# A change to a kernel

A Trainium2 kernel in Tile for eight cores. Each change is traced through the code before it is run; then its result is given, and at the end why.

## The inputs

From the reference program:

~~~python
kernel_name = 'mk_xattn_seq_d1_seqx_r4_cb2d96'
~~~

The reference program's inputs, by name, type and shape, before any split over the cores:

~~~text
x: bfloat16 [16, 512, 256]
ctx_1024: bfloat16 [16, 1601, 256]
L0_xattn_Wq: bfloat16 [256, 256]
L0_xattn_bq: bfloat16 [256]
L0_xattn_Wk: bfloat16 [256, 256]
L0_xattn_bk: bfloat16 [256]
L0_xattn_Wv: bfloat16 [256, 256]
L0_xattn_bv: bfloat16 [256]
L0_xattn_Wo: bfloat16 [256, 256]
L0_xattn_bo: bfloat16 [256]
L0_xattn_W1: bfloat16 [256, 1024]
L0_xattn_b1: bfloat16 [1024]
L0_xattn_W2: bfloat16 [1024, 256]
L0_xattn_b2: bfloat16 [256]
L0_xattn_ln_q_g: bfloat16 [256]
L0_xattn_ln_q_b: bfloat16 [256]
L0_xattn_ln_ff_g: bfloat16 [256]
L0_xattn_ln_ff_b: bfloat16 [256]
~~~

## The kernel

This version passes the check below. Lines that stand in the diff are not repeated here, as marked.

~~~python
from concourse import mybir
import concourse.bass as bass
from concourse.masks import make_identity
# ... lines 4 to 16 stand in the diff
def kernel(tc, ins, outs):
    nc = tc.nc
    out = outs[0]
    x_d, c_d = ins["x"], ins["ctx_1024"]
# ... lines 21 to 157 stand in the diff
                nc.tensor.matmul(p[:], lhsT=WqP[:, c, g].rearrange("p j e -> p (j e)"), rhs=xnT[b][:, c, :],
# ... lines 159 to 323 stand in the diff
            rec = wp.tile([128, 16], FP, name="rec")
# ... lines 325 to 345 stand in the diff
~~~

## The check

Each version is built for the chip and then run in the instruction-level simulator with its race detector on. The run must end, and the outputs must be finite and agree with the reference within bounds. A version can fail by a data race, a semaphore race, a deadlock, NaN or inf, wrong values, a read of memory that it has not written, or a refusal by the build. The simulator fills memory that was never written with NaN and refuses most reads of bytes that still belong to an earlier tile. Tile gives a tile its slot at its first write; tiles of one tag take their slots in the order in which the code first writes them, while other ready work may be reordered; a deadlock over slots is found when the kernel is built.

## Change 1, to the kernel above

~~~diff
--- before.py
+++ after.py
@@ -4,13 +4,16 @@
 from concourse.kernels.custom_comms.mesh import tile_mesh_allgather_device
 AF = mybir.ActivationFunctionType
 OP = mybir.AluOpType
+AX = mybir.AxisListType
 FP = mybir.dt.float32
 BF = mybir.dt.bfloat16
+U32 = mybir.dt.uint32
 ET = mybir.EngineType
 NB, LQ, D, LK, H, FF = 2, 512, 256, 1601, 16, 1024
-NT = 13
-TAIL = LK - 12 * 128
+NT = 12
+K0, K1 = 1536, 1600
 EPS = 1e-5
+ONE2 = 0x3F803F80
 def input_shard_spec():
     ax = ("core_a", "core_b", "hbm")
     return {"x": (ax, None, None), "ctx_1024": (ax, None, None)}
@@ -21,137 +24,116 @@
     W = {k[len("L0_xattn_"):]: v for k, v in ins.items() if k.startswith("L0_xattn_")}
     const = tc.sbuf_pool(name="const", bufs=1)
     work = tc.sbuf_pool(name="work", bufs=2)
-    ptp = tc.sbuf_pool(name="ptp", bufs=5)
+    ptp = tc.sbuf_pool(name="ptp", bufs=4)
     ps = tc.psum_pool(name="ps", bufs=1)
     with const as cp, work as wp, ptp as pp, ps as psp, tc.manual_schedule(
-        engines={ET.PE, ET.Activation}
+        engines={ET.PE, ET.Activation, ET.DVE}
     ):
-        def S_tile(dt=FP):
-            return psp.tile([128, 1536 if dt == FP else 3072], dt, name="S", tag="S", bufs=2)
+        def S_tile():
+            return psp.tile([128, 3, 512], FP, name="S", tag="S", bufs=2)
         def M_tile(shape, dt=FP):
             return psp.tile(shape, dt, name="M", tag="M")
-        xs, cs = [], []
-        for b in range(NB):
-            xs.append(cp.tile([128, 4, 256], BF, name=f"x{b}"))
-            cs.append(cp.tile([128, NT, 256], BF, name=f"c{b}"))
+        xs = [cp.tile([128, 4, 256], BF, name=f"x{b}") for b in range(NB)]
+        cs = [cp.tile([128, NT + 1, 256], BF, name=f"c{b}") for b in range(NB)]
         def load_x(b, eng):
             eng.dma_start(out=xs[b][:], in_=x_d[b].rearrange("(p t) d -> p t d", t=4))
         def load_c(b, eng, part):
             if part < 4:
                 eng.dma_start(
                     out=cs[b][:, 3 * part:3 * part + 3, :],
-                    in_=c_d[b, 0:1536, :].rearrange("(p i) d -> p i d", i=12)[:, 3 * part:3 * part + 3, :],
+                    in_=c_d[b, 0:K0, :].rearrange("(p i) d -> p i d", i=NT)[:, 3 * part:3 * part + 3, :],
                 )
             else:
-                eng.dma_start(out=cs[b][0:TAIL, 12, :], in_=c_d[b, 1536:LK, :])
+                eng.dma_start(out=cs[b][0:LK - K0, NT, :], in_=c_d[b, K0:LK, :])
         wraw = {}
         def load_w(nm, eng):
             t = cp.tile([128, 2, 256], BF, name=f"{nm}_raw")
             eng.dma_start(out=t[:], in_=W[nm].rearrange("(c p) n -> p c n", p=128))
             wraw[nm] = t
         load_x(0, nc.sync)
+        load_w("Wq", nc.scalar)
+        load_c(0, nc.sync, 0)
         load_w("Wk", nc.scalar)
-        load_c(0, nc.sync, 0)
-        load_w("Wq", nc.scalar)
-        load_c(0, nc.sync, 1)
-        rows = cp.tile([24, 128], BF, name="rows")
-        nc.gpsimd.memset(rows[:], 0.0)
+        rowsA = cp.tile([12, 128], BF, name="rowsA")
+        rowsB = cp.tile([14, 128], BF, name="rowsB")
+        nc.gpsimd.memset(rowsA[:], 0.0)
         ident = cp.tile([128, 128], BF, name="ident")
         make_identity(nc, ident[:])
-        rv = rows[:].rearrange("r (j e) -> r j e", e=32)
+        half = cp.tile([128, 4], FP, name="half")
+        nc.gpsimd.memset(half[:], -0.5)
+        WqP = cp.tile([128, 2, 4, 4, 32], BF, name="WqP")
+        WqR = cp.tile([128, 2, 4, 4, 32], BF, name="WqR")
+        WkP = cp.tile([128, 2, 4, 4, 32], BF, name="WkP")
+        for t in (WkP, WqR, WqP):
+            nc.gpsimd.memset(t[:].bitcast(U32), 0)
+        rv = rowsA[:].rearrange("r (j e) -> r j e", e=32)
+        nc.scalar.dma_start(out=rv[4:8, :, 0:16], in_=W["bk"].rearrange("(g j e) -> g j e", g=4, e=16))
+        nc.scalar.dma_start(out=rowsA[8:10, :], in_=W["ln_q_g"].rearrange("(c p) -> c p", p=128))
+        nc.scalar.dma_start(out=rowsA[10:12, :], in_=W["ln_q_b"].rearrange("(c p) -> c p", p=128))
         nc.scalar.dma_start(out=rv[0:4, :, 0:16], in_=W["bq"].rearrange("(g j e) -> g j e", g=4, e=16))
-        nc.scalar.dma_start(out=rv[4:8, :, 0:16], in_=W["bk"].rearrange("(g j e) -> g j e", g=4, e=16))
-        for k, nm in enumerate(["ln_q_g", "ln_q_b", "ln_ff_g", "ln_ff_b", "bv"]):
-            nc.scalar.dma_start(out=rows[8 + 2 * k:10 + 2 * k, :], in_=W[nm].rearrange("(c p) -> c p", p=128))
-        load_c(0, nc.sync, 2)
-        load_c(0, nc.sync, 3)
-        load_c(0, nc.sync, 4)
+        for part in (1, 2, 3, 4):
+            load_c(0, nc.sync, part)
         load_w("Wv", nc.sync)
         load_x(1, nc.sync)
+        for k, nm in enumerate(["ln_ff_g", "ln_ff_b", "bv"]):
+            nc.sync.dma_start(out=rowsB[2 * k:2 * k + 2, :], in_=W[nm].rearrange("(c p) -> c p", p=128))
+        nc.sync.dma_start(out=rowsB[6:14, :], in_=W["b1"].rearrange("(c p) -> c p", p=128))
         for part in range(5):
             load_c(1, nc.sync, part)
         WoP = cp.tile([128, 4, 256], BF, name="WoP")
-        nc.gpsimd.memset(WoP[:], 0.0)
-        for j in range(4):
-            nc.sync.dma_start(
-                out=WoP[32 * j:32 * j + 16, :, :],
-                in_=W["Wo"].rearrange("(g j e) n -> j e g n", g=4, e=16)[j],
-            )
-        load_w("Wo", nc.sync)
         W1 = cp.tile([128, 2, 1024], BF, name="W1")
-        nc.sync.dma_start(out=W1[:], in_=W["W1"].rearrange("(c p) n -> p c n", p=128))
         W2 = cp.tile([128, 8, 256], BF, name="W2")
-        nc.sync.dma_start(out=W2[:], in_=W["W2"].rearrange("(c p) n -> p c n", p=128))
-        b1r = cp.tile([1, 1024], BF, name="b1r")
-        nc.sync.dma_start(out=b1r[:], in_=W["b1"].rearrange("(o n) -> o n", o=1))
         b2r = cp.tile([1, 256], BF, name="b2r")
-        nc.sync.dma_start(out=b2r[:], in_=W["b2"].rearrange("(o n) -> o n", o=1))
         bor = cp.tile([1, 256], BF, name="bor")
-        nc.sync.dma_start(out=bor[:], in_=W["bo"].rearrange("(o n) -> o n", o=1))
-        half = cp.tile([128, 4], FP, name="half")
-        nc.gpsimd.memset(half[:], -0.5)
-        ones_r = cp.tile([1, 512], BF, name="ones_r")
-        nc.gpsimd.memset(ones_r[:], 1.0)
-        WqP = cp.tile([128, 2, 4, 4, 32], BF, name="WqP")
-        WkP = cp.tile([128, 2, 4, 4, 32], BF, name="WkP")
-        nc.gpsimd.memset(WqP[:], 0.0)
-        nc.gpsimd.memset(WkP[:], 0.0)
-        Va = []
-        for b in range(NB):
-            t = cp.tile([128, NT, H, 32], BF, name=f"V{b}")
-            nc.gpsimd.memset(t[:], 1.0)
-            Va.append(t)
-        cps = M_tile([128, 24], BF)
-        nc.tensor.transpose(cps[:], rows[:], ident[0:24, 0:24])
-        cols = cp.tile([128, 24], FP, name="cols")
-        nc.vector.tensor_copy(cols[:], cps[:])
-        colsb = cp.tile([128, 24], BF, name="colsb")
-        nc.vector.tensor_copy(colsb[:], cps[:])
-        gq, bqc, gf = cols[:, 8:10], colsb[:, 10:12], cols[:, 12:14]
-        bfc, bvc = colsb[:, 14:16], colsb[:, 16:18]
-        def head_view(nm, c):
-            return wraw[nm][:, c, :].rearrange("p (g j e) -> p g j e", g=4, e=16)
-        for c in range(2):
-            nc.vector.tensor_copy(WkP[:, c, :, :, 0:16], head_view("Wk", c))
-        for c in range(2):
-            nc.vector.tensor_copy(WqP[:, c, :, :, 0:16], head_view("Wq", c))
-        qb_ps = M_tile([128, 4])
-        for g in range(4):
-            for c in range(2):
-                nc.tensor.matmul(qb_ps[:, g:g + 1], lhsT=WqP[:, c, g].rearrange("p j e -> p (j e)"),
-                                 rhs=bqc[:, c:c + 1], start=(c == 0), stop=(c == 1))
-        qb = cp.tile([128, 4], FP, name="qb")
-        nc.vector.tensor_add(qb[:], qb_ps[:], cols[:, 0:4])
-        nc.vector.tensor_scalar_mul(qb[:], qb[:], 0.25)
-        for c in range(2):
-            nc.vector.tensor_scalar(WqP[:, c, :, :, 0:16], head_view("Wq", c), gq[:, c:c + 1], 0.25, OP.mult, OP.mult)
+        def late_loads():
+            nc.gpsimd.memset(WoP[:].bitcast(U32), 0)
+            for j in range(4):
+                nc.sync.dma_start(
+                    out=WoP[32 * j:32 * j + 16, :, :],
+                    in_=W["Wo"].rearrange("(g j e) n -> j e g n", g=4, e=16)[j],
+                )
+            load_w("Wo", nc.sync)
+            nc.sync.dma_start(out=W1[:], in_=W["W1"].rearrange("(c p) n -> p c n", p=128))
+            nc.sync.dma_start(out=W2[:], in_=W["W2"].rearrange("(c p) n -> p c n", p=128))
+            nc.sync.dma_start(out=b2r[:], in_=W["b2"].rearrange("(o n) -> o n", o=1))
+            nc.sync.dma_start(out=bor[:], in_=W["bo"].rearrange("(o n) -> o n", o=1))
         xnT = [None] * NB
         qT = [[None] * 4 for _ in range(NB)]
         kT = [[None] * 4 for _ in range(NB)]
         cT = [None] * NB
-        ctxT = [[None] * 4 for _ in range(NB)]
-        def layer_norm(src, dst, nm):
+        Va = [cp.tile([128, NT + 1, H, 32], BF, name=f"V{b}") for b in range(NB)]
+        V1 = [cp.tile([128, H, 32], BF, name=f"Vl{b}") for b in range(NB)]
+        Kl = [cp.tile([128, 4, 128], BF, name=f"Kl{b}") for b in range(NB)]
+        ctx_at = {}
+        def ln_stats(src, nt):
             st = wp.tile([128, 4, 6], FP, name="st")
             mv = wp.tile([128, 4, 2], FP, name="mv")
-            for t in range(4):
+            for t in range(nt):
                 nc.vector.bn_stats(st[:, t, :], src[:, t, :])
-            for t in range(4):
+            for t in range(nt):
                 nc.vector.bn_aggr(mv[:, t, :], st[:, t, :])
             ve = wp.tile([128, 4], FP, name="ve")
-            nc.vector.tensor_scalar_add(ve[:], mv[:, :, 1], EPS)
+            nc.vector.tensor_scalar_add(ve[:, 0:nt], mv[:, 0:nt, 1], EPS)
             rs = wp.tile([128, 4], FP, name="rs")
-            nc.gpsimd.tensor_tensor(rs[:], ve[:], half[:], OP.pow)
-            for t in range(4):
+            nc.gpsimd.tensor_tensor(rs[:, 0:nt], ve[:, 0:nt], half[:, 0:nt], OP.pow)
+            return mv, rs
+        def ln_apply(src, dst, mv, rs, nt):
+            for t in range(nt):
                 nc.vector.tensor_scalar(dst[:, t, :], src[:, t, :], mv[:, t, 0:1], rs[:, t:t + 1], OP.subtract, OP.mult)
-        def x_norm(b):
-            xn = wp.tile([128, 4, 256], BF, name="xn")
-            layer_norm(xs[b], xn, "q")
-            p = M_tile([128, 2, 512], BF)
-            for t in range(4):
+        def transpose_rows(src, dst, nt, copy):
+            p = M_tile([128, 2, 128 * nt], BF)
+            for t in range(nt):
                 for c in range(2):
-                    nc.tensor.transpose(p[:, c, t * 128:(t + 1) * 128], xn[:, t, c * 128:(c + 1) * 128], ident[:])
+                    nc.tensor.transpose(p[:, c, t * 128:(t + 1) * 128], src[:, t, c * 128:(c + 1) * 128], ident[:])
+            copy(dst, p[:])
+        def x_norm(b, mid=None):
+            xn = wp.tile([128, 4, 256], BF, name="xn", bufs=1)
+            mv, rs = ln_stats(xs[b], 4)
+            if mid:
+                mid()
+            ln_apply(xs[b], xn, mv, rs, 4)
             xnT[b] = cp.tile([128, 2, 512], BF, name=f"xnT{b}")
-            nc.vector.tensor_copy(xnT[b][:], p[:])
+            transpose_rows(xn, xnT[b][:], 4, nc.vector.tensor_copy)
         def q_proj(b, g):
             p = M_tile([128, 512])
             for c in range(2):
@@ -159,165 +141,319 @@
                                  start=(c == 0), stop=(c == 1))
             qT[b][g] = cp.tile([128, 512], BF, name=f"qT{b}_{g}")
             nc.vector.tensor_scalar_add(qT[b][g][:], p[:], qb[:, g:g + 1])
-        def c_tr(b, i0, n, big, eng):
+        def c_tr(b, part, copy):
             if cT[b] is None:
-                cT[b] = cp.tile([128, 2, NT * 128], BF, name=f"cT{b}")
-            w = n * 128 if i0 + n < NT else (n - 1) * 128 + TAIL
-            pt = S_tile(BF) if big else M_tile([128, 1024], BF)
-            p = pt[:, 0:2 * n * 128].rearrange("p (c q) -> p c q", c=2)
+                cT[b] = cp.tile([128, 2, LK + 7], BF, name=f"cT{b}")
+            n, w = (3, 384) if part < 4 else (1, LK - K0)
+            p = M_tile([128, 2, 384], BF)
             for k in range(n):
-                m = TAIL if i0 + k == 12 else 128
+                m = min(128, w)
                 for c in range(2):
-                    nc.tensor.transpose(p[:, c, k * 128:k * 128 + m], cs[b][0:m, i0 + k, c * 128:(c + 1) * 128], ident[0:m, 0:m])
-            o = cT[b][:, :, i0 * 128:i0 * 128 + w]
-            if eng == "a":
-                nc.scalar.copy(o, p[:, :, 0:w])
+                    nc.tensor.transpose(p[:, c, k * 128:k * 128 + m], cs[b][0:m, 3 * part + k, c * 128:(c + 1) * 128], ident[0:m, 0:m])
+            copy(cT[b][:, :, 384 * part:384 * part + w], p[:, :, 0:w])
+        def k_proj(b, g, lo, hi, act=False):
+            if kT[b][g] is None:
+                kT[b][g] = cp.tile([128, LK + 7], BF, name=f"kT{b}_{g}")
+            p = M_tile([128, 512])
+            for c in range(2):
+                nc.tensor.matmul(p[:, 0:hi - lo], lhsT=WkP[:, c, g].rearrange("p j e -> p (j e)"),
+                                 rhs=cT[b][:, c, lo:hi], start=(c == 0), stop=(c == 1))
+            o = kT[b][g][:, lo:hi]
+            if act:
+                nc.scalar.activation(o, p[:, 0:hi - lo], AF.Identity, bias=cols[:, 4 + g:5 + g])
             else:
-                nc.vector.tensor_copy(o, p[:, :, 0:w])
-        def k_proj(b, g, n0, n1, big, eng):
-            if kT[b][g] is None:
-                kT[b][g] = cp.tile([128, NT * 128], BF, name=f"kT{b}_{g}")
-                nc.gpsimd.memset(kT[b][g][:, LK:], 0.0)
-            p = S_tile() if big else M_tile([128, 512])
-            for lo in range(n0, n1, 512):
-                hi = min(lo + 512, n1)
+                nc.vector.tensor_scalar_add(o, p[:, 0:hi - lo], cols[:, 4 + g:5 + g])
+            if hi == LK:
+                nc.vector.tensor_scalar_mul(Kl[b][:, g, :].rearrange("p (j e) -> p j e", e=32)[:, :, g],
+                                            quad[:], kT[b][g][:, K1:LK])
+        def v_proj(b, i):
+            p = M_tile([128, 2, 256])
+            for k in range(2):
                 for c in range(2):
-                    nc.tensor.matmul(p[:, lo - n0:hi - n0], lhsT=WkP[:, c, g].rearrange("p j e -> p (j e)"),
-                                     rhs=cT[b][:, c, lo:hi], start=(c == 0), stop=(c == 1))
-            o = kT[b][g][:, n0:n1]
-            if eng == "a":
-                nc.scalar.activation(o, p[:, 0:n1 - n0], AF.Identity, bias=cols[:, 4 + g:5 + g])
-            else:
-                nc.vector.tensor_scalar_add(o, p[:, 0:n1 - n0], cols[:, 4 + g:5 + g])
-        def v_proj(b, i):
-            n = 2 if i < 12 else 1
+                    nc.tensor.matmul(p[:, k, :], lhsT=cT[b][:, c, (i + k) * 128:(i + k + 1) * 128], rhs=wraw["Wv"][:, c, :],
+                                     start=(c == 0), stop=(c == 1))
+            nc.vector.tensor_copy(Va[b][:, i:i + 2, :, 0:16], p[:].rearrange("p n (h e) -> p n h e", e=16))
+        def v_tail(b):
             p = M_tile([128, 2, 256])
-            m = 128 if i < 12 else TAIL
-            for k in range(n):
+            for r in range(2):
                 for c in range(2):
-                    nc.tensor.matmul(p[0:m, k, :], lhsT=cT[b][:, c, (i + k) * 128:(i + k) * 128 + m], rhs=wraw["Wv"][:, c, :],
+                    nc.tensor.matmul(p[64 * r:64 * r + 64, 0, :], lhsT=cT[b][:, c, K0:K1], rhs=wraw["Wv"][:, c, :],
                                      start=(c == 0), stop=(c == 1))
-            nc.vector.tensor_copy(Va[b][0:m, i:i + n, :, 0:16],
-                                  p[0:m, 0:n, :].rearrange("p n (h e) -> p n h e", e=16))
+            nc.vector.tensor_copy(Va[b][:, NT, :, 0:16], p[:, 0, :].rearrange("p (h e) -> p h e", e=16))
+        def v_last(b):
+            p = M_tile([128, 256])
+            for c in range(2):
+                nc.tensor.matmul(p[:], lhsT=cT[b][:, c, K1:LK].to_broadcast([128, 128]), rhs=wraw["Wv"][:, c, :],
+                                 start=(c == 0), stop=(c == 1))
+            mk = maskh[:].unsqueeze(2)
+            nc.vector.tensor_tensor(V1[b][:, :, 0:16], p[:].rearrange("p (h e) -> p h e", e=16),
+                                    mk.to_broadcast([128, H, 16]), OP.mult)
+            nc.vector.tensor_copy(V1[b][:, :, 16:32], mk.to_broadcast([128, H, 16]))
+        def setup_cols():
+            p = M_tile([128, 14], BF)
+            nc.tensor.transpose(p[:], rowsB[:], ident[0:14, 0:14])
+            nc.vector.tensor_copy(colsB[:], p[:])
+            nc.vector.tensor_copy(colsBb[:], p[:, 0:6])
         def setup_o():
             p = M_tile([1, 256])
             for c in range(2):
-                nc.tensor.matmul(p[:], lhsT=bvc[:, c:c + 1], rhs=wraw["Wo"][:, c, :], start=(c == 0), stop=(c == 1))
+                nc.tensor.matmul(p[:], lhsT=colsBb[:, 4 + c:5 + c], rhs=wraw["Wo"][:, c, :], start=(c == 0), stop=(c == 1))
             r = cp.tile([1, 256], BF, name="bo2")
             nc.vector.tensor_add(r[:], p[:], bor[:])
             nc.sync.dma_start(out=WoP[16:17, 0, :], in_=r[:])
-        b1f = cp.tile([1, 1024], BF, name="b1f")
-        def setup_ff(h):
-            p = M_tile([1, 512])
-            for c in range(2):
-                nc.tensor.matmul(p[:], lhsT=bfc[:, c:c + 1], rhs=W1[:, c, h * 512:(h + 1) * 512], start=(c == 0), stop=(c == 1))
-            nc.vector.tensor_add(b1f[:, h * 512:(h + 1) * 512], p[:], b1r[:, h * 512:(h + 1) * 512])
+        def setup_ff():
+            p = M_tile([128, 8])
+            for f in range(8):
+                for c in range(2):
+                    nc.tensor.matmul(p[:, f:f + 1], lhsT=W1[:, c, f * 128:(f + 1) * 128], rhs=colsBb[:, 2 + c:3 + c],
+                                     start=(c == 0), stop=(c == 1))
+            nc.vector.tensor_add(b1c[:], p[:], colsB[:, 6:14])
         def setup_w():
             for c in range(2):
-                nc.vector.tensor_scalar_mul(W1[:, c, :], W1[:, c, :], gf[:, c:c + 1])
+                nc.vector.tensor_scalar_mul(W1[:, c, :], W1[:, c, :], colsB[:, c:c + 1])
             nc.vector.tensor_scalar_mul(W2[:], W2[:], 0.5)
-        st8 = {}
-        def o_proj(b, tp):
-            if tp == 0:
-                st8["x2", b] = wp.tile([128, 4, 256], FP, name="x2")
-            p = M_tile([128, 2, 256])
-            for k in range(2):
-                t = 2 * tp + k
-                for g in range(4):
-                    nc.tensor.matmul(p[:, k, :], lhsT=ctxT[b][g][:, t * 128:(t + 1) * 128], rhs=WoP[:, g, :],
-                                     start=(g == 0), stop=(g == 3))
-            nc.vector.tensor_add(st8["x2", b][:, 2 * tp:2 * tp + 2, :], p[:], xs[b][:, 2 * tp:2 * tp + 2, :])
-        def ff_norm(b):
-            hn = wp.tile([128, 4, 256], BF, name="hn")
-            layer_norm(st8["x2", b], hn, "f")
-            p = M_tile([128, 2, 512], BF)
-            for t in range(4):
+        class Chunk:
+            def __init__(self, b, t0, nt, ev_tag):
+                self.b, self.t0, self.nt, self.ev_tag = b, t0, nt, ev_tag
+                self.nq = 128 * nt
+            def o_proj(self, h):
+                b, n = self.b, min(2, self.nt)
+                if h == 0:
+                    self.x2 = wp.tile([128, 4, 256], FP, name="x2")
+                p = M_tile([128, 2, 256])
+                for k in range(n):
+                    t = self.t0 + 2 * h + k
+                    for g in range(4):
+                        tile, off = ctx_at[b, g, t]
+                        nc.tensor.matmul(p[:, k, :], lhsT=tile[:, off:off + 128], rhs=WoP[:, g, :],
+                                         start=(g == 0), stop=(g == 3))
+                lo = 2 * h
+                nc.vector.tensor_add(self.x2[:, lo:lo + n, :], p[:, 0:n, :],
+                                     xs[b][:, self.t0 + lo:self.t0 + lo + n, :])
+            def norm(self):
+                self.hn = wp.tile([128, 4, 256], BF, name="hn", bufs=1)
+                mv, rs = ln_stats(self.x2, self.nt)
+                ln_apply(self.x2, self.hn, mv, rs, self.nt)
+            def trans(self):
+                self.hT = wp.tile([128, 2, 512], BF, name="hT", bufs=1)
+                transpose_rows(self.hn, self.hT[:, :, 0:self.nq], self.nt, nc.vector.tensor_copy)
+                self.hb = wp.tile([128, 8 * self.nq], BF, name="hb", bufs=1)
+                self.th = wp.tile([128, 2048], BF, name="th", bufs=1)
+            def ff1(self, f0):
+                nq, n = self.nq, 512 // self.nq
+                p = M_tile([128, n, nq])
+                for k in range(n):
+                    for c in range(2):
+                        nc.tensor.matmul(p[:, k, :], lhsT=W1[:, c, (f0 + k) * 128:(f0 + k + 1) * 128],
+                                         rhs=self.hT[:, c, 0:nq], start=(c == 0), stop=(c == 1))
+                hv = self.hb[:].rearrange("p (f q) -> p f q", f=8)[:, f0:f0 + n, :]
+                if n == 1:
+                    nc.vector.tensor_scalar_add(hv[:, 0, :], p[:, 0, :], b1c[:, f0:f0 + 1])
+                else:
+                    nc.vector.tensor_tensor(hv, p[:], b1c[:, f0:f0 + n].unsqueeze(2).to_broadcast([128, n, nq]), OP.add)
+            def silu(self, lo, hi):
+                th = self.th[:, 0:hi - lo]
+                nc.scalar.activation(th, self.hb[:, lo:hi], AF.Tanh, scale=0.5)
+                nc.vector.scalar_tensor_tensor(self.hb[:, lo:hi], th, 1.0, self.hb[:, lo:hi], OP.add, OP.mult)
+            def ff2(self, h):
+                n = min(2, self.nt)
+                if h == 0:
+                    self.y = wp.tile([128, self.nt, 256], BF, name=f"y{self.nt}", bufs=1 if self.nt > 1 else 2)
+                av = self.hb[:].rearrange("p (f q) -> p f q", f=8)
+                p = M_tile([128, 2, 256])
+                for k in range(n):
+                    t = 2 * h + k
+                    for f in range(8):
+                        nc.tensor.matmul(p[:, k, :], lhsT=av[:, f, t * 128:(t + 1) * 128], rhs=W2[:, f, :],
+                                         start=(f == 0), stop=False)
+                    nc.tensor.matmul(p[:, k, :], lhsT=ones_r[:], rhs=b2r[:], start=False, stop=True)
+                nc.vector.tensor_add(self.y[:, 2 * h:2 * h + n, :], p[:, 0:n, :], self.x2[:, 2 * h:2 * h + n, :])
+            def gather(self):
+                for t in range(0, self.nt, 2):
+                    n = min(2, self.nt - t)
+                    ev = cp.tile([128, 8, n * 256], BF, name="ev", tag="ev", bufs=2)
+                    tile_mesh_allgather_device(tc, ev[:], self.y[:, t:t + n, :].rearrange("p t d -> p (t d)"),
+                                               "R p f -> S p R f", replica_groups=[list(range(8))])
+                    for r in range(8):
+                        nc.sync.dma_start(
+                            out=out[2 * r + self.b].rearrange("(p t) d -> p t d", t=4)[:, self.t0 + t:self.t0 + t + n, :],
+                            in_=ev[:, r, :].rearrange("p (t d) -> p t d", d=256))
+            def pieces(self):
+                nh = (self.nt + 1) // 2
+                l = [lambda h=h: self.o_proj(h) for h in range(nh)] + [self.norm, self.trans]
+                n = 512 // self.nq
+                step = 2048 if self.nq > 128 else 512
+                done = 0
+                for f0 in range(0, 8, n):
+                    l.append(lambda f0=f0: self.ff1(f0))
+                    while (f0 + n) * self.nq >= done + step:
+                        l.append(lambda lo=done, hi=done + step: self.silu(lo, hi))
+                        done += step
+                l += [lambda h=h: self.ff2(h) for h in range(nh)] + [self.gather]
+                return l
+        cols = cp.tile([128, 12], FP, name="cols")
+        colsb = cp.tile([128, 2], BF, name="colsb")
+        colsB = cp.tile([128, 14], FP, name="colsB")
+        colsBb = cp.tile([128, 6], BF, name="colsBb")
+        b1c = cp.tile([128, 8], FP, name="b1c")
+        qb = cp.tile([128, 4], FP, name="qb")
+        quad = cp.tile([128, 4], FP, name="quad")
+        maskh = cp.tile([128, H], FP, name="maskh")
+        orow = cp.tile([128, 1], FP, name="orow")
+        ones_r = cp.tile([1, 128], BF, name="ones_r")
+        iv = ident[:].rearrange("p (j e) -> p j e", e=32)
+        def wview(nm, c):
+            return wraw[nm][:, c, :].rearrange("p (g j e) -> p g j e", g=4, e=16)
+        def mid0():
+            for c in range(2):
+                nc.vector.tensor_copy(WkP[:, c, :, :, 0:16], wview("Wk", c))
+            c_tr(0, 0, nc.scalar.copy)
+            nc.vector.reduce_sum(orow[:], iv[:, :, 16:18], axis=AX.XY)
+            nc.vector.reduce_sum(quad[:], iv[:], axis=AX.X)
+            p = M_tile([128, 12], BF)
+            nc.tensor.transpose(p[:], rowsA[:], ident[0:12, 0:12])
+            nc.vector.tensor_copy(cols[:], p[:])
+            nc.vector.tensor_copy(colsb[:], p[:, 10:12])
+            nc.vector.tensor_scalar_add(cols[:, 4:8], cols[:, 4:8], orow[:])
+            k_proj(0, 0, 0, 384, act=True)
+            for c in range(2):
+                nc.vector.tensor_scalar(WqP[:, c, :, :, 0:16], wview("Wq", c), cols[:, 8 + c:9 + c], 0.25, OP.mult, OP.mult)
+            for c in range(2):
+                nc.vector.tensor_copy(WqR[:, c, :, :, 0:16], wview("Wq", c))
+            p = M_tile([128, 4])
+            for g in range(4):
                 for c in range(2):
-                    nc.tensor.transpose(p[:, c, t * 128:(t + 1) * 128], hn[:, t, c * 128:(c + 1) * 128], ident[:])
-            hT = wp.tile([128, 2, 512], BF, name="hT")
-            nc.vector.tensor_copy(hT[:], p[:])
-            st8["hT", b] = hT
-            st8["act", b] = wp.tile([128, 8, 512], BF, name="act", bufs=1)
-        def ff1(b, f):
-            p = M_tile([128, 512])
-            for c in range(2):
-                nc.tensor.matmul(p[:], lhsT=W1[:, c, f * 128:(f + 1) * 128], rhs=st8["hT", b][:, c, :], start=(c == 0), stop=False)
-            nc.tensor.matmul(p[:], lhsT=b1f[:, f * 128:(f + 1) * 128], rhs=ones_r[:], start=False, stop=True)
-            th = wp.tile([128, 512], BF, name="th")
-            nc.scalar.activation(th[:], p[:], AF.Tanh, scale=0.5)
-            nc.vector.scalar_tensor_tensor(st8["act", b][:, f, :], th[:], 1.0, p[:], OP.add, OP.mult)
-        def ff2(b, tp):
-            if tp == 0:
-                st8["y", b] = cp.tile([128, 4, 256], BF, name=f"y{b}")
-            p = M_tile([128, 2, 256])
-            for k in range(2):
-                t = 2 * tp + k
-                for f in range(8):
-                    nc.tensor.matmul(p[:, k, :], lhsT=st8["act", b][:, f, t * 128:(t + 1) * 128], rhs=W2[:, f, :],
-                                     start=(f == 0), stop=False)
-                nc.tensor.matmul(p[:, k, :], lhsT=ones_r[:, 0:128], rhs=b2r[:], start=False, stop=True)
-            nc.vector.tensor_add(st8["y", b][:, 2 * tp:2 * tp + 2, :], p[:], st8["x2", b][:, 2 * tp:2 * tp + 2, :])
-        def gather(b):
-            ev = cp.tile([128, 8, 1024], BF, name="ev", tag="ev")
-            tile_mesh_allgather_device(tc, ev[:], st8["y", b][:].rearrange("p t d -> p (t d)"), "R p f -> S p R f",
-                                       replica_groups=[list(range(8))])
-            for r in range(8):
-                nc.sync.dma_start(out=out[2 * r + b].rearrange("(p t) d -> p (t d)", t=4), in_=ev[:, r, :])
-        x_norm(0)
+                    nc.tensor.matmul(p[:, g:g + 1], lhsT=WqR[:, c, g].rearrange("p j e -> p (j e)"),
+                                     rhs=colsb[:, c:c + 1], start=(c == 0), stop=(c == 1))
+            nc.vector.tensor_add(qb[:], p[:], cols[:, 0:4])
+            nc.vector.tensor_scalar_mul(qb[:], qb[:], 0.25)
+        x_norm(0, mid0)
         q_proj(0, 0)
-        for k in range(4):
-            c_tr(0, 3 * k, 3 if k < 3 else 4, True, "a" if k % 2 else "v")
-        k_proj(0, 0, 0, 1536, True, "a")
-        k_proj(0, 0, 1536, LK, True, "v")
+        for b in range(NB):
+            nc.gpsimd.memset(Va[b][:, :, :, 16:32].bitcast(U32), ONE2)
+            nc.gpsimd.memset(Kl[b][:].bitcast(U32), 0)
+            if b == 0:
+                nc.gpsimd.memset(ones_r[:], 1.0)
+                nc.gpsimd.tensor_copy(maskh[:].rearrange("p (g j) -> p g j", g=4), iv[:, :, 0:4].rearrange("p j g -> p g j"))
+                late_loads()
         bg = []
+        add = bg.append
+        def ctr(b, part):
+            add(lambda: c_tr(b, part, nc.vector.tensor_copy))
+        def kp(b, g, lo, hi):
+            add(lambda: k_proj(b, g, lo, hi))
+        def vp(b, i):
+            add(lambda: v_proj(b, i))
+        def qk_all(b, g):
+            add(lambda: q_proj(b, g))
+            kp(b, g, 1152, LK)
+            for lo in (0, 384, 768):
+                kp(b, g, lo, lo + 384)
+        vp(0, 0)
+        ctr(0, 1)
+        kp(0, 0, 384, 768)
+        vp(0, 2)
+        ctr(0, 2)
+        kp(0, 0, 768, 1152)
+        vp(0, 4)
+        ctr(0, 3)
+        vp(0, 6)
+        ctr(0, 4)
+        kp(0, 0, 1152, LK)
+        vp(0, 8)
+        vp(0, 10)
+        add(lambda: v_tail(0))
+        add(lambda: v_last(0))
+        qk_all(0, 1)
+        add(lambda: setup_cols())
+        qk_all(0, 2)
+        add(lambda: x_norm(1))
+        qk_all(0, 3)
+        for part in range(5):
+            ctr(1, part)
+        add(setup_o)
+        add(setup_ff)
+        add(setup_w)
         for i in range(0, NT, 2):
-            bg.append(lambda i=i: v_proj(0, i))
-        def qk_bg(b, g):
-            bg.append(lambda: q_proj(b, g))
-            for n0 in range(0, LK, 512):
-                bg.append(lambda n0=n0: k_proj(b, g, n0, min(n0 + 512, LK), False, "v"))
-        for g in range(1, 4):
-            qk_bg(0, g)
-        bg.append(setup_o)
-        bg.append(lambda: setup_ff(0))
-        bg.append(lambda: setup_ff(1))
-        bg.append(setup_w)
-        bg.append(lambda: x_norm(1))
-        for i in range(0, NT, 4):
-            bg.append(lambda i=i: c_tr(1, i, min(4, NT - i), False, "v"))
-        for i in range(0, NT, 2):
-            bg.append(lambda i=i: v_proj(1, i))
+            vp(1, i)
+        add(lambda: v_tail(1))
+        add(lambda: v_last(1))
         for g in range(4):
-            qk_bg(1, g)
-        def finalize_bg(b):
-            l = [lambda: o_proj(b, 0), lambda: o_proj(b, 1), lambda: ff_norm(b)]
-            l += [lambda f=f: ff1(b, f) for f in range(8)]
-            l += [lambda: ff2(b, 0), lambda: ff2(b, 1), lambda: gather(b)]
-            return l
-        seq = [(b, g, i, j) for b in range(NB) for g in range(4) for i in range(NT) for j in range(4)]
-        units = [seq[k:k + 3] for k in range(0, len(seq), 3)]
+            qk_all(1, g)
         O = {}
-        def emit_qk(u):
-            s = S_tile()
-            for k, (b, g, i, j) in enumerate(u):
-                m = 128
-                nc.tensor.matmul(s[0:m, k * 512:(k + 1) * 512], lhsT=kT[b][g][32 * j:32 * j + 32, i * 128:i * 128 + m],
-                                 rhs=qT[b][g][32 * j:32 * j + 32, :], start=True, stop=True)
-            pt = pp.tile([128, 1536], BF, name="pt")
-            m = 128
-            nc.scalar.activation(pt[0:m, 0:512 * len(u)], s[0:m, 0:512 * len(u)], AF.Exp)
-            return pt
-        def emit_pv(u, pt):
-            for k, (b, g, i, j) in enumerate(u):
-                m = 128 if i < 12 else TAIL
-                if i == 0 and j == 0:
-                    O[b, g] = psp.tile([128, 512], FP, name="O", tag="O")
-                nc.tensor.matmul(O[b, g][32 * j:32 * j + 32, :], lhsT=Va[b][0:m, i, 4 * g + j, :],
-                                 rhs=pt[0:m, k * 512:(k + 1) * 512], start=(i == 0), stop=(i == 12))
-                if i == 12 and j == 3:
-                    fin(b, g)
-        def fin(b, g):
-            o = O[b, g]
+        class Pass:
+            def __init__(self, b, gs, q0, nq, tails, last=None):
+                self.b, self.gs, self.q0, self.nq = b, gs, q0, nq
+                self.tails = tails
+                self.last = last
+                self.started = set()
+            def out_tile(self):
+                if not hasattr(self, "o"):
+                    self.o = psp.tile([128, 512], FP, name="O", tag="O")
+                return self.o
+            def pv(self, lhsT, rhs, j, k, stop):
+                o = self.out_tile()
+                st = j not in self.started
+                self.started.add(j)
+                nc.tensor.matmul(o[32 * j:32 * j + 32, k * self.nq:(k + 1) * self.nq], lhsT=lhsT, rhs=rhs,
+                                 start=st, stop=stop, skip_group_check=True)
+        def full_job(P, i, j):
+            def qk(s):
+                for k, g in enumerate(P.gs):
+                    nc.tensor.matmul(s[:, k * P.nq:(k + 1) * P.nq], lhsT=kT[P.b][g][32 * j:32 * j + 32, i * 128:(i + 1) * 128],
+                                     rhs=qT[P.b][g][32 * j:32 * j + 32, P.q0:P.q0 + P.nq], start=True, stop=True,
+                                     skip_group_check=True)
+            def pv(pt):
+                for k, g in enumerate(P.gs):
+                    P.pv(Va[P.b][:, i, 4 * g + j, :], pt[:, k * P.nq:(k + 1) * P.nq], j, k, False)
+            return qk, pv
+        tail_pt = {}
+        def tail_units(P):
+            np_ = len(P.tails)
+            w = np_ * P.nq
+            def job(j):
+                def qk(s):
+                    for k, pr in enumerate(P.tails):
+                        for r, g in enumerate(pr):
+                            nc.tensor.matmul(s[64 * r:64 * r + 64, k * P.nq:(k + 1) * P.nq],
+                                             lhsT=kT[P.b][g][32 * j:32 * j + 32, K0:K1],
+                                             rhs=qT[P.b][g][32 * j:32 * j + 32, P.q0:P.q0 + P.nq], start=True, stop=True,
+                                             skip_group_check=True)
+                return qk
+            def last(s):
+                gl = [g for pr in P.tails for g in pr]
+                for n, g in enumerate(gl):
+                    nc.tensor.matmul(s[:, 0:P.nq], lhsT=Kl[P.b][:, g, :], rhs=qT[P.b][g][:, P.q0:P.q0 + P.nq],
+                                     start=(n == 0), stop=(n == len(gl) - 1))
+            def keep(n, pt):
+                for k, pr in enumerate(P.tails):
+                    for r, g in enumerate(pr):
+                        tail_pt.setdefault((P.b, g, P.q0), {})[n] = (pt, r, k)
+            return [([job(0), job(1), job(2)], w, lambda pt: keep(0, pt)),
+                    ([job(3), last], w, lambda pt: keep(1, pt))]
+        def pass_pv_tail(P):
+            for k, g in enumerate(P.gs):
+                d = tail_pt[P.b, g, P.q0]
+                for j in range(4):
+                    pt, r, kk = d[0 if j < 3 else 1]
+                    bank = j if j < 3 else 0
+                    P.pv(Va[P.b][64 * r:64 * r + 64, NT, 4 * g + j, :],
+                         pt[64 * r:64 * r + 64, bank, kk * P.nq:(kk + 1) * P.nq], j, k, False)
+            for k, g in enumerate(P.gs):
+                d = tail_pt[P.b, g, P.q0]
+                pt, r, kk = d[1]
+                for j in range(4):
+                    P.pv(V1[P.b][:, 4 * g + j, :], pt[:, 1, 0:P.nq], j, k, True)
+        chunks = [Chunk(0, 0, 4, "ev"), Chunk(1, 0, 2, "evA"), Chunk(1, 2, 1, "evB"), Chunk(1, 3, 1, "evC")]
+        passes = [
+            Pass(0, [0], 0, 512, [(0, 1)]), Pass(0, [1], 0, 512, []),
+            Pass(0, [2], 0, 512, [(2, 3)]), Pass(0, [3], 0, 512, [], chunks[0]),
+            Pass(1, [0, 1], 0, 256, [(0, 1)]), Pass(1, [2, 3], 0, 256, [(2, 3)], chunks[1]),
+            Pass(1, [0, 1, 2, 3], 256, 128, [(0, 1), (2, 3)], chunks[2]),
+            Pass(1, [0, 1, 2, 3], 384, 128, [(0, 1), (2, 3)], chunks[3]),
+        ]
+        def fin(P):
+            o = P.out_tile()
             t1 = wp.tile([128, 512], FP, name="t1")
             nc.vector.transpose(t1[:], o[:])
             v1 = t1[:].rearrange("p (b c) -> p b c", c=32)
@@ -325,21 +461,60 @@
             nc.vector.reciprocal(rec[:], v1[:, :, 16])
             t2 = wp.tile([128, 512], BF, name="t2")
             nc.vector.tensor_tensor(t2[:].rearrange("p (b c) -> p b c", c=32), v1, rec[:].unsqueeze(2).to_broadcast([128, 16, 32]), OP.mult)
-            ctxT[b][g] = cp.tile([128, 512], BF, name=f"ctxT{b}_{g}")
-            nc.vector.transpose(ctxT[b][g][:], t2[:])
-            if g == 3:
-                bg.extend(finalize_bg(b))
+            ct = wp.tile([128, 512], BF, name="ct", bufs=6)
+            nc.vector.transpose(ct[:], t2[:])
+            for k, g in enumerate(P.gs):
+                for t in range(P.nq // 128):
+                    ctx_at[P.b, g, P.q0 // 128 + t] = (ct, k * P.nq + t * 128)
+            if P.last is not None:
+                bg.extend(P.last.pieces())
+        units = []
+        for P in passes:
+            pend = []
+            for i in range(NT):
+                for j in range(4):
+                    pend.append(full_job(P, i, j))
+            tl = tail_units(P) if P.tails else []
+            for n in range(0, 48, 3):
+                js = pend[n:n + 3]
+                units.append(dict(qk=[q for q, _ in js], w=512, pv=[v for _, v in js], P=P))
+            for qks, w, keep in tl:
+                units.append(dict(qk=qks, w=w, keep=keep, P=P))
+            units[-1]["end"] = P
+        def emit_qk(u):
+            s = S_tile()
+            n = len(u["qk"])
+            for k, q in enumerate(u["qk"]):
+                q(s[:, k, :])
+            if "keep" in u:
+                pt = pp.tile([128, 3, 512], BF, name="ptt", tag="ptt", bufs=4)
+                w = u["w"]
+                if n == 2 and "end" in u and len(u["P"].tails) == 2:
+                    nc.scalar.activation(pt[:, 0, 0:w], s[:, 0, 0:w], AF.Exp)
+                    nc.scalar.activation(pt[:, 1, 0:u["P"].nq], s[:, 1, 0:u["P"].nq], AF.Exp)
+                else:
+                    nc.scalar.activation(pt[:, 0:n, 0:w], s[:, 0:n, 0:w], AF.Exp)
+                u["keep"](pt)
+            else:
+                pt = pp.tile([128, 3, 512], BF, name="pt", tag="pt")
+                nc.scalar.activation(pt[:], s[:], AF.Exp)
+            u["pt"] = pt
+        def emit_pv(u):
+            if "pv" in u:
+                for k, v in enumerate(u["pv"]):
+                    v(u["pt"][:, k, :])
+            if "end" in u:
+                pass_pv_tail(u["end"])
+                fin(u["end"])
         LAG = 2
-        pts = []
         for n, u in enumerate(units):
-            pts.append(emit_qk(u))
-            cnt = 2 if n < 30 else 1
-            for _ in range(cnt):
+            emit_qk(u)
+            for _ in range(2 if n in (4, 8, 12) else 1):
                 if bg:
                     bg.pop(0)()
             if n >= LAG:
-                emit_pv(units[n - LAG], pts[n - LAG])
+                emit_pv(units[n - LAG])
         for n in range(len(units) - LAG, len(units)):
-            emit_pv(units[n], pts[n])
+            emit_pv(units[n])
         while bg:
             bg.pop(0)()
~~~

### Trace

1. Hunks, in order.
 - Constants: NT 13→12, K0=1536, K1=1600, ONE2, U32, AX.
 - Setup: ptp bufs 5→4; DVE joins the manual schedule; S becomes [128,3,512] FP; rows splits into rowsA/rowsB; Va keeps its 13 slots, now NT + 1, with the tail in slot NT; new V1, Kl, WqR; late loads.
 - Helpers: LN split in two; k_proj and v_proj rewritten; v_tail and v_last new; the FF moves to class Chunk; gather runs per one or two row tiles, with ev at bufs=2.
 - Attention: Pass, full_job, tail_units, pass_pv_tail; PSUM tags S, M, O; SBUF tags pt, ptt.
 - fin and driver: ct with bufs=6, ptt, units, LAG, pop schedule.

2. PSUM space. S is 3×2048 B = 3 banks × 2 bufs = 6, M 1, O 1: 8 banks. The largest M tiles, [128,512] FP and [128,2,512] BF, are 2048 B. It fits exactly.

3. SBUF space.
 - const: x 4096, c 13312, four raw weights 4096, rows and ident 768, three padded weights 6144, WoP/W1/W2 10240, b2r/bor/bo2 1536, V 26624, V1 and Kl 4096, xnT 4096, qT 8192, kT 8×3232=25856, cT 12864, ev 16384, smalls 672. Total 138976.
 - work: 43520 (x2 8192, hb 8192, ct 6144, th 4096, y 4096, t1 4096, t2 2048, xn/hn/hT 6144, statistics 512).
 - ptp: 8×3072=24576.
 - Sum 207072 against about 208 KiB, so about 5,800 B remain. Whether the unseen gather helper takes SBUF of its own does not show here.

4. Are bg items traced before their readers? Indices 0–14 are batch 0's V and K for g=0, and 15–19 are qk_all(0,1). Pops are one per unit, two at n=4, 8, 12.
 - K columns 384 are written at n=2 and read by unit 4 (i=3); 768 at n=4 for unit 8; 1152 at n=8 for unit 12.
 - V: vp2 at n=3, with i=2 first consumed at n=4; vp4 at n=5 against n=7; vp8 at n=9 against n=12; vp10 at n=10 against n=15.
 - Units 16 and 17, the pass-0 tail, need qT[0][1] (n=12) and kT[0][1] K0:K1 with Kl (n=13). Every write is traced first.

5. Later passes. From n=13 the index is n+3. Group 2 is done by n=22 (unit 34 starts pass 2), group 3 by n=28 (tail unit 50), and the last batch-1 item, index 67, at n=64 (pass 4 starts at 68). The list is then empty, and no read precedes its writer.

6. Can slots deadlock? fin of pass 3 runs at n=69; chunk 0's 17 pieces run n=70..86. The seventh ct (pass 6, n=123) reuses pass 0's slot, last read at n=71. Chunk 1 has ten pieces at n=106..115, chunk 2 nine at 124..132, and chunk 3 drains after the loop. hn, hT, hb and th with bufs=1 therefore never overlap. ptt: passes 0 and 2 hold four; pass 4's two take pass 0's slots, last read at pass 1's end. PE, ACT and DVE all follow code order, and in that order each reused slot's last access is traced before the next tile's first write, so the order is acyclic.

7. Are the tail numbers right? `quad[p,j]` is 1 on quadrant j, so Kl column 32j+g holds head 4g+j's last key. `last` sums over g, giving row 32j+g its own score and other rows 0, whose exp is 1. `maskh` selects row 32j+g for h=4g+j: V1's zero rows drop the rest, and its columns 16:32 add the denominator. Keys 1536..1599 take 64 rows; v_tail writes them to both halves, matching r. 1536+64+1=1601 keys.

8. orow adds 1 to K rows 16 and 17. The matching q rows are zero (WqP and WqR memset, bq padded by rowsA's memset), so scores do not move.

9. Unwritten reads. Exp over `pt[:, 0:n, 0:w]`: each pair fills partitions 0–63 and 64–127. In passes 6 and 7 w=256 but `last` fills only 128 columns; `if n == 2 and "end" in u and len(u["P"].tails) == 2` splits that read. rowsB has rows 0..5 and 6..13, all fourteen. cT column 1600 comes from the 65-column transpose; its odd count also zeroes one half-word past the end, which is not read. Va columns 16:32 are memset for all 13 slots before v_proj. No NaN byte is reached.

10. Accumulation bits. In passes 4–7 one O bank holds two or four groups. `st = j not in self.started` gives start once per quadrant; the Trainium skill's PSUM page says a start clears the bits of the whole bank on that quadrant and that later groups then overwrite. Columns are disjoint. The QK starts repeat in a bank but accumulate nothing. `last` is alone in bank 1 while job(3) is in bank 0.

11. Does pass_pv_tail mix row tiles in one bank? In pass 4, g=0 uses rows 0–63 for j=0..3, then g=1 rows 64–127 for j=0..3, all into O. The array tiles (0,32j) and (64,32j) are disjoint and write the same bank × quadrant, four matmuls apart. The Trainium skill's PSUM page names two TensorE writes from different row tiles into one bank × quadrant as a collision if they overlap; Tile adds only queue order here. The destination columns differ, so values in order are right. Whether the simulator's detector models PE overlap is not shown. This stays open as the main risk.

12. Operand legality. The Kl write takes kT's bf16 column as a per-partition scalar, which the Trainium skill's scalar-operand page allows at its own dtype. ONE2 has seven low zero bits, 23 significant bits, so it is exact even through fp32. gpsimd touches SBUF only. ff1's tensor_tensor has one PSUM input. v_last's lhsT is a step-0 free dim. K=64 operands start at 64 on both sides.

13. FF path. b1c is computed before setup_w scales W1, bg being in that order. Silu windows: nq=512 after f=3 and 7; nq=256 after the last; nq=128 after each four. W2 is halved to match (th+1)·h. The ct row 16 value is 1, times WoP[16,0]=bo2, and zero rows follow.

14. Gather: five calls instead of two, with ev slots reused. The reuse protocol is in the unseen helper; the earlier single ev slot already relied on it. The out slice `[:, t0+t:t0+t+n, :]` covers tiles 0..3 of each batch once.

15. Forecast: indices, slots, bits and values close. The riskiest new access is the r=1 tail PV into O beside r=0. Its values are protected by disjoint columns and the single start, but its bank overlap is closed by no printed line. No certain failure precedes it, so a pass is likelier, with a bank-conflict report as the main alternative.

Verdict before the run: it passes the check (chance of passing: 62 in 100).

### Result

The version failed with a data race.

~~~text
concourse.bass_interp.WorkerRaceCondition: Worker process crashed during simulation: 1 (exit code 1), 2 (exit code 1), 3 (exit code 1), 4 (exit code 1), 5 (exit code 1), 6 (exit code 1), 7 (exit code 1), 8 (exit code 1)
Worker 1 raised bass_rust.PsumBankConflict: PSUM bank conflict (core 0): PE WRITE(O_1373) and the earlier PE WRITE(O_1373) both use PSUM bank 7, partitions 0-31, and nothing orders them: the earlier instruction is PE instruction #1926 and engine PE is only synchronized with PE instructions through #1852. PSUM collision: two Tensor Engine matmuls from different row tiles (stationary operands at SBUF partitions 0 and 64, tiling mode 64x32) write the same PSUM bank quadrant (partitions 0-31 and 0-31) without ordering. The PE array runs different row tiles of one tiling mode concurrently; on trn2  [cut]
Prior Instruction I-1771 :  PE Matmult out=[dt.float32@O_1373_set:[[512, 32], [1, 256]]] in=[dt.bfloat16@ptt_1660_set:[[1536, 64], [1, 256]], dt.bfloat16@V1_160_set+6144:[[6656, 64], [1, 32]]] start_tensor_calc=False stop_tensor_calc=False tile_size=(64, 32) tile_position=(0, 0) ldweights=False  layer=timed_kernel
Current Instruction I-1775 :  PE Matmult out=[dt.float32@O_1373_set+256:[[512, 32], [1, 256]]] in=[dt.bfloat16@ptt_1660_set+98304:[[1536, 64], [1, 256]], dt.bfloat16@V1_160_set+432256:[[6656, 64], [1, 32]]] start_tensor_calc=False stop_tensor_calc=False tile_size=(64, 32) tile_position=(64, 0) ldweights=False  layer=timed_kernel
Prior Instruction Traceback:
File "kernel.py", line 516, in kernel
emit_pv(units[n - LAG])
File "kernel.py", line 507, in emit_pv
pass_pv_tail(u["end"])
File "kernel.py", line 440, in pass_pv_tail
P.pv(Va[P.b][64 * r:64 * r + 64, NT, 4 * g + j, :],
File "kernel.py", line
~~~

## Trying a fix

Step 11 found it. #1926 is the earlier matmul, I-1771, at row tile (0, 0); I-1775 is at (64, 0); PE is synchronized only through #1852. Passes 6 and 7 alternate likewise. The repair contracts 128 rows against half-zeroed copies of V's tail, leaving one row tile.

~~~diff
--- before.py
+++ after.py
@@ -102,5 +102,5 @@
         kT = [[None] * 4 for _ in range(NB)]
         cT = [None] * NB
-        Va = [cp.tile([128, NT + 1, H, 32], BF, name=f"V{b}") for b in range(NB)]
+        Va = [cp.tile([128, NT + 2, H, 32], BF, name=f"V{b}") for b in range(NB)]
         V1 = [cp.tile([128, H, 32], BF, name=f"Vl{b}") for b in range(NB)]
         Kl = [cp.tile([128, 4, 128], BF, name=f"Kl{b}") for b in range(NB)]
@@ -180,5 +180,8 @@
                     nc.tensor.matmul(p[64 * r:64 * r + 64, 0, :], lhsT=cT[b][:, c, K0:K1], rhs=wraw["Wv"][:, c, :],
                                      start=(c == 0), stop=(c == 1))
-            nc.vector.tensor_copy(Va[b][:, NT, :, 0:16], p[:, 0, :].rearrange("p (h e) -> p h e", e=16))
+            for r in range(2):
+                nc.vector.tensor_scalar_mul(Va[b][:, NT + r, :, 0:16], p[:, 0, :].rearrange("p (h e) -> p h e", e=16),
+                                            hm[:, r:r + 1])
+                nc.vector.tensor_scalar_mul(Va[b][:, NT + r, :, 16:32], Va[b][:, NT + r, :, 16:32], hm[:, r:r + 1])
         def v_last(b):
             p = M_tile([128, 256])
@@ -299,4 +302,5 @@
         qb = cp.tile([128, 4], FP, name="qb")
         quad = cp.tile([128, 4], FP, name="quad")
+        hm = cp.tile([128, 2], FP, name="hm")
         maskh = cp.tile([128, H], FP, name="maskh")
         orow = cp.tile([128, 1], FP, name="orow")
@@ -311,4 +315,5 @@
             nc.vector.reduce_sum(orow[:], iv[:, :, 16:18], axis=AX.XY)
             nc.vector.reduce_sum(quad[:], iv[:], axis=AX.X)
+            nc.vector.reduce_sum(hm[:], ident[:].rearrange("p (r e) -> p r e", e=64), axis=AX.X)
             p = M_tile([128, 12], BF)
             nc.tensor.transpose(p[:], rowsA[:], ident[0:12, 0:12])
@@ -438,6 +443,6 @@
                     pt, r, kk = d[0 if j < 3 else 1]
                     bank = j if j < 3 else 0
-                    P.pv(Va[P.b][64 * r:64 * r + 64, NT, 4 * g + j, :],
-                         pt[64 * r:64 * r + 64, bank, kk * P.nq:(kk + 1) * P.nq], j, k, False)
+                    P.pv(Va[P.b][:, NT + r, 4 * g + j, :],
+                         pt[:, bank, kk * P.nq:(kk + 1) * P.nq], j, k, False)
             for k, g in enumerate(P.gs):
                 d = tail_pt[P.b, g, P.q0]
~~~

Every PV matmul into O now contracts 128 partitions, so no two row tiles meet there. The other half of pt holds finite exponentials of the paired group, and zero values and zero ones remove them from sums and denominators. The extra V slots take 2048 B and the mask 32 B, leaving about 3,700 B of the roughly 5,800 B counted. The gather helper's space and faults that the race hid remain the risks. Chance of passing: 77 in 100.

The patched version passed the check.

The pass confirms that contracting all 128 partitions removes the reported conflict, though the patched version was not run on a chip. The patch cures the fault and adds no wait between the products: every tail product into `O` now uses the same full row tile. It gives up the 64-row slicing of these products and 2080 B of SBUF for two slots and a mask. The extra reduction and the masking lines were not tested apart.

## Why change 1 failed

The deciding rule stands in the message and in the Trainium skill's PSUM page: different row tiles of one tiling mode run concurrently and may not write one bank and quadrant together. Before the change, `lhsT=Va[b][0:m, i, 4 * g + j, :]` started every product into `O` at partition 0.

A chip could fail here too: that page reports measured error 1004 at four or more fp32 columns per matmul, and these write 256. This exact spacing is not run there.

The trace in hindsight. Step 11 went wrong. It had the pair and the skill's rule, then took comfort from the columns in place of a verdict: "The destination columns differ, so values in order are right. Whether the simulator's detector models PE overlap is not shown."

Disjoint columns do not help, because the rule counts bank and quadrant, not address. Queue order does not help either, because row tiles overlap. The detector's reach was indeed not printed, but the page's rule was, and this pair breaks it whatever the detector reports.

Step 15 repeated the error as "Its values are protected by disjoint columns and the single start" and let an open, unconditional violation rank below a pass. The patched version keeps the columns, the start flags and the order of the products; it changes the contraction to all 128 partitions, with masked V slots, and passes.

Steps 2 and 10, on the PSUM space and the start bits, hold.

To carry over. When a change slices a matmul's contraction into partition ranges, such as 0-63 and 64-127, list the row tile, bank and quadrant of every product into one PSUM tile. Writes from two row tiles of one tiling mode into one bank and quadrant, with only queue order between them, are a fault even at disjoint columns.
